# A change to a kernel

A Trainium2 kernel in Tile for eight cores. Each change is traced through the code before it is run; then its result is given, and at the end why.

## The inputs

From the reference program:

~~~python
kernel_name = 'mk_seq_preln_d1_jaxref_r8_c0f5d7'
_drawn_inputs = setup_float32
def setup_float32(seed: int=0):
    np.random.seed(seed)
    _w = jnp.asarray
    def _L0_attn_setup():
        import jax, jax.numpy as jnp
        import numpy as np
        EPS = 1e-08
        def log_g(x):
            return jnp.where(x >= 0, jnp.log(jax.nn.relu(x) + 0.5 + EPS), -jax.nn.softplus(-x) + EPS)
        key = jax.random.key(0)
        k_x, k_w = jax.random.split(key)
        B, S, D, H = (8, 512, 128, 128)
        x_t = jax.random.normal(k_x, (B, S, D), dtype=jnp.float32)
        std = np.sqrt(2.0 / (5.0 * (3 * H)))
        W = jax.random.normal(k_w, (3 * H, D), dtype=jnp.float32) * std
        return {'x_t': x_t, 'W': W}
    _L0_attn_in = _L0_attn_setup()
    def _L0_ffn_setup():
        import jax, jax.numpy as jnp
        import numpy as np
        B, S, D, E, F = (2, 256, 128, 8, 512)
        key = jax.random.key(0)
        k1, k2, k3, k4 = jax.random.split(key, 4)
        x = jax.random.normal(k1, (B, S, D), dtype=jnp.float32)
        gate_w = jax.random.normal(k2, (E, D), dtype=jnp.float32) * 0.02
        w1 = jax.random.normal(k3, (E, D, F), dtype=jnp.float32) * 0.02
        w2 = jax.random.normal(k4, (E, F, D), dtype=jnp.float32) * 0.02
        return {'x': x, 'gate_w': gate_w, 'w1': w1, 'w2': w2}
    _L0_ffn_in = _L0_ffn_setup()
    _d = {'L0_attn_x_t': _L0_attn_in['x_t'], 'L0_attn_W': _L0_attn_in['W'], 'L0_ffn_gate_w': _L0_ffn_in['gate_w'], 'L0_ffn_w1': _L0_ffn_in['w1'], 'L0_ffn_w2': _L0_ffn_in['w2']}
    _x0 = _d['L0_attn_x_t']
    _d['L0_attn_x_t'] = jax.random.normal(jax.random.fold_in(jax.random.key(0), 1), (16, 256, 128), dtype=_x0.dtype)
    del _x0
    return _d
def setup_float32(seed=0):
    import zlib
    import numpy as np
    out = dict(_drawn_inputs(seed))
    spreads = {}
    factors = {}
    for name, (base, spread) in spreads.items():
        noise = np.random.default_rng([zlib.crc32(name.encode()), seed]).standard_normal(out[name].shape)
        drawn = base * np.exp(spread * noise) if base else spread * noise
        out[name] = jnp.asarray(drawn.astype(out[name].dtype))
    for name, factor in factors.items():
        out[name] = (out[name] * factor).astype(out[name].dtype)
    return out
def setup_inputs():
    return {k: jnp.asarray(v).astype(jnp.bfloat16) for k, v in setup_float32(0).items()}
~~~

## The kernel

This version passes the check below.

~~~python
import concourse.bass as bass
from concourse import mybir
from concourse.libnrt import PhysicalAddress
from concourse.replica_groups import get_dma_mask_from_physical, logical_to_physical_core_id
AF = mybir.ActivationFunctionType
OP = mybir.AluOpType
AX = mybir.AxisListType
BF = mybir.dt.bfloat16
F16 = mybir.dt.float16
F32 = mybir.dt.float32
U32 = mybir.dt.uint32
I32 = mybir.dt.int32
ET = mybir.EngineType
B, S, D, E, F = 16, 256, 128, 8, 512
T = 4
C = 64
NS = E * C
NX = D + E + 2
LN_EPS = 1e-05
EPS = 1e-08
def mask_to_root(arm, r):
    base = arm.logical - arm.logical % 8
    node = arm.node_id_4
    return get_dma_mask_from_physical(logical_to_physical_core_id(base + r, node), logical_to_physical_core_id(base, node))
def input_shard_spec():
    return {"L0_attn_x_t": (("core_a", "core_b", "hbm"), None, None)}
def kernel(tc, ins, outs):
    nc = tc.nc
    out = outs[0]
    x_in = ins["L0_attn_x_t"]
    w_in = ins["L0_attn_W"]
    gw_in = ins["L0_ffn_gate_w"]
    w1_in = ins["L0_ffn_w1"]
    w2_in = ins["L0_ffn_w2"]
    with (
        tc.sbuf_pool(name="const", bufs=1) as cp,
        tc.sbuf_pool(name="work", bufs=4) as wp,
        tc.tile_pool(name="psa", bufs=3, space=bass.MemoryType.PSUM) as psa,
        tc.tile_pool(name="psb", bufs=2, space=bass.MemoryType.PSUM) as psb,
        tc.tile_pool(name="psr", bufs=1, space=bass.MemoryType.PSUM) as psr,
        tc.tile_pool(name="psx", bufs=2, space=bass.MemoryType.PSUM) as psx,
    ):
        x = cp.tile([128, 2, 2, D], BF, name="x")
        w = cp.tile([128, 3, D], BF, name="w")
        gw = cp.tile([E, D], BF, name="gw")
        xv = x_in[:, :, :].rearrange("b (p j) d -> b p j d", j=2)
        nc.sync.dma_start(out=x[:, 0], in_=xv[0])
        nc.scalar.dma_start(out=x[:, 1], in_=xv[1])
        nc.sync.dma_start(out=w[:], in_=w_in[:, :].rearrange("(c p) d -> p c d", p=128))
        nc.scalar.dma_start(out=gw[:], in_=gw_in[:, :])
        w1 = cp.tile([128, E, F], BF, name="w1")
        w2 = cp.tile([128, E, 4, D], BF, name="w2")
        for e in range(0, E, 4):
            nc.sync.dma_start(out=w1[:, e : e + 4], in_=w1_in[e : e + 4, :, :].rearrange("e d f -> d e f"))
            nc.sync.dma_start(out=w2[:, e : e + 4], in_=w2_in[e : e + 4, :, :].rearrange("e (p c) d -> p e c d", c=4))
        eps = cp.tile([128, 1], F32, name="eps")
        mhalf = cp.tile([128, 2], F32, name="mhalf")
        onesb = cp.tile([128, 128], BF, name="onesb")
        ident = cp.tile([128, 128], BF, name="ident")
        identh = cp.tile([128, 128], F16, name="identh")
        aug = cp.tile([128, 2, NX], F32, name="aug")
        tri = cp.tile([128, 128], BF, name="tri")
        iota8 = cp.tile([128, 2, E], F32, name="iota8")
        base = cp.tile([1, 2, E], BF, name="base")
        iotas = cp.tile([128, NS], F16, name="iotas")
        iotap = cp.tile([128, 4], F32, name="iotap")
        every = [cp.tile([128, 8, 2, D], BF, name=f"every{b}") for b in range(2)]
        nc.vector.memset(onesb[:], 1.0)
        nc.vector.memset(eps[:], LN_EPS)
        nc.vector.memset(mhalf[:], -0.5)
        for i in range(2):
            nc.vector.memset(aug[:, i, D + E : D + E + 1], (-1.0 if i == 0 else 1.0) / D)
            nc.vector.memset(aug[:, i, D + E + 1 : NX], (-1.0 if i == 0 else 1.0) / D**1.5)
        nc.gpsimd.affine_select(out=ident[:], in_=onesb[:], compare_op=OP.is_equal, fill=0.0, base=0,
                                pattern=[[-1, 128]], channel_multiplier=1)
        nc.gpsimd.affine_select(out=tri[:], in_=onesb[:], compare_op=OP.is_gt, fill=0.0, base=0,
                                pattern=[[1, 128]], channel_multiplier=-1)
        nc.gpsimd.iota(iota8[:], pattern=[[0, 2], [1, E]], base=0, channel_multiplier=0, allow_small_or_imprecise_dtypes=True)
        nc.gpsimd.iota(base[:], pattern=[[0, 2], [C, E]], base=0, channel_multiplier=0, allow_small_or_imprecise_dtypes=True)
        nc.gpsimd.iota(iotas[:], pattern=[[1, NS]], base=0, channel_multiplier=0, allow_small_or_imprecise_dtypes=True)
        nc.gpsimd.iota(iotap[:], pattern=[[2 * C, 4]], base=0, channel_multiplier=1, allow_small_or_imprecise_dtypes=True)
        for b in range(2):
            nc.gpsimd.memset(every[b][:], 0.0)
        wT = cp.tile([128, 3, 128], BF, name="wT")
        st = cp.tile([128, 4, 6], F32, name="st")
        mv = cp.tile([128, 4, 2], F32, name="mv")
        sd = cp.tile([128, 4], F32, name="sd")
        rs = cp.tile([128, 4], F32, name="rs")
        xn = cp.tile([128, 4, D], BF, name="xn")
        xnT = [cp.tile([128, S], BF, name=f"xnT{b}") for b in range(2)]
        sp = [cp.tile([128, 2, S], F32, name=f"sp{b}") for b in range(2)]
        dd = [cp.tile([128, S], F32, name=f"d{b}") for b in range(2)]
        gsum = cp.tile([E, 1], F32, name="gsum")
        gm = cp.tile([E, 1], F32, name="gm")
        gwc = cp.tile([E, D], F32, name="gwc")
        xr = cp.tile([128, 4, 128], F32, name="xr")
        fg = [cp.tile([128, S], F32, name=f"fg{b}") for b in range(2)]
        sh = [cp.tile([128, S], F32, name=f"sh{b}") for b in range(2)]
        gg = [cp.tile([128, S], F32, name=f"gg{b}") for b in range(2)]
        v = [cp.tile([128, S], F32, name=f"v{b}") for b in range(2)]
        hT = [cp.tile([128, S], F32, name=f"hT{b}") for b in range(2)]
        res = [cp.tile([128, 2, D], BF, name=f"res{b}") for b in range(2)]
        m8 = [cp.tile([128, 2, 8], F32, name=f"m8{b}") for b in range(2)]
        i8 = [cp.tile([128, 2, 8], U32, name=f"i8{b}") for b in range(2)]
        mask = [cp.tile([128, 2, E], BF, name=f"mask{b}") for b in range(2)]
        prod = [cp.tile([128, 2, E], F32, name=f"prod{b}") for b in range(2)]
        slot = [cp.tile([128, 2], F32, name=f"slot{b}") for b in range(2)]
        slot16 = [cp.tile([128, 2], F16, name=f"slot16{b}") for b in range(2)]
        nm = [cp.tile([128, 2, 2], F32, name=f"nm{b}") for b in range(2)]
        st2 = [cp.tile([128, 6], F32, name=f"st2{b}") for b in range(2)]
        va = [cp.tile([128, 2, 2], F32, name=f"va{b}") for b in range(2)]
        vs = [cp.tile([128, 2], F32, name=f"vs{b}") for b in range(2)]
        rs2 = [cp.tile([128, 2], F32, name=f"rs2{b}") for b in range(2)]
        xc = [cp.tile([128, 2, D], BF, name=f"xc{b}") for b in range(2)]
        sq = [cp.tile([128, D], F32, name=f"sq{b}") for b in range(2)]
        P = [cp.tile([128, 2, NS], BF, name=f"P{b}") for b in range(2)]
        xs = [[cp.tile([128, NS // 2], BF, name=f"xs{b}{i}") for i in range(2)] for b in range(2)]
        srow = [cp.tile([128, S], F16, name=f"srow{b}") for b in range(2)]
        PT = [[cp.tile([128, S], BF, name=f"PT{b}{q}") for q in range(4)] for b in range(2)]
        warm = cp.tile([128, 1], F32, name="warm")
        def stats(b):
            for j in range(2):
                nc.vector.bn_stats(st[:, 2 * b + j], x[:, b, j])
            for j in range(2):
                nc.vector.bn_aggr(mv[:, 2 * b + j], st[:, 2 * b + j])
            bs = slice(2 * b, 2 * b + 2)
            nc.scalar.activation(sd[:, bs], mv[:, bs, 1], AF.Sqrt, bias=eps[:])
        def normed(b):
            bs = slice(2 * b, 2 * b + 2)
            pn = psb.tile([128, 2, 128], BF, tag="pb", name="pn")
            nc.vector.reciprocal(rs[:, bs], sd[:, bs])
            for j in range(2):
                t = 2 * b + j
                nc.vector.tensor_scalar(xn[:, t], x[:, b, j], mv[:, t, 0:1], rs[:, t : t + 1],
                                        op0=OP.subtract, op1=OP.mult)
                nc.tensor.transpose(pn[:, j], xn[:, t], ident[:])
            return pn
        def gates(b, pn):
            nc.vector.tensor_copy(xnT[b][:].rearrange("d (p j) -> d j p", j=2), pn[:])
            g = psa.tile([128, 2, S], F32, tag="pa", name="gfi")
            for c in range(2):
                nc.tensor.matmul(g[:, c], lhsT=wT[:, c], rhs=xnT[b][:], start=True, stop=True)
            nc.scalar.activation(sp[b][:], g[:], AF.Softplus, scale=-1.0)
        def scan(b, gh):
            nc.vector.scalar_tensor_tensor(gg[b][:], gh[:, b], 0.5 + EPS, sh[b][:], op0=OP.add, op1=OP.max)
            nc.vector.scalar_tensor_tensor(v[b][:], fg[b][:], 1.0, gg[b][:], op0=OP.subtract, op1=OP.mult)
            nc.vector.tensor_tensor_scan(hT[b][:], fg[b][:], v[b][:], 0.0, op0=OP.mult, op1=OP.add)
        def add_state(b):
            for j in range(2):
                hj = hT[b][:].rearrange("d (p j) -> d j p", j=2)[:, j]
                nc.tensor.matmul(x1[b][:, j], lhsT=hj, rhs=aug[:, 1], start=False, stop=j == 1)
        def second_norm(b):
            nc.scalar.copy(nm[b][:], x1[b][:, :, D + E : NX])
            nc.scalar.activation(sq[b][:], x1[b][:, 0, 0:D], AF.Square, bias=nm[b][:, 0, 1:2], scale=D**-0.5,
                                 accum_out=va[b][:, 0, 1:2])
            nc.vector.bn_stats(st2[b][:], x1[b][:, 1, 0:D])
            nc.vector.bn_aggr(va[b][:, 1], st2[b][:])
        def centre(b):
            for j in range(2):
                nc.scalar.activation(xc[b][:, j], x1[b][:, j, 0:D], AF.Identity, bias=nm[b][:, j, 0:1])
        def route(b):
            lg = x1[b][:, :, D : D + E]
            for j in range(2):
                nc.vector.max(m8[b][:, j], lg[:, j])
            for j in range(2):
                nc.vector.max_index(i8[b][:, j], m8[b][:, j], lg[:, j])
            nc.vector.tensor_tensor(mask[b][:], iota8[:], i8[b][:, :, 0:1].to_broadcast([128, 2, E]), op=OP.is_equal)
            rk = psr.tile([128, 2, E], F32, tag="pr", name="rk")
            nc.tensor.matmul(rk[:], lhsT=onesb[0:1, :], rhs=base[:], start=True, stop=False)
            nc.tensor.matmul(rk[:, 0], lhsT=tri[:], rhs=mask[b][:, 0], start=False, stop=False)
            nc.tensor.matmul(rk[:, 1], lhsT=onesb[:], rhs=mask[b][:, 0], start=False, stop=False)
            nc.tensor.matmul(rk[:, 1], lhsT=tri[:], rhs=mask[b][:, 1], start=False, stop=True)
            return rk
        def rstd(b):
            nc.vector.tensor_scalar(vs[b][:], va[b][:, :, 1], LN_EPS, None, op0=OP.add)
            nc.gpsimd.tensor_tensor(rs2[b][:], vs[b][:], mhalf[:], op=OP.pow)
        def slots(b, rk):
            nc.vector.tensor_tensor(prod[b][:], mask[b][:], rk[:], op=OP.mult)
            nc.vector.tensor_reduce(slot[b][:], prod[b][:], axis=AX.X, op=OP.add)
            nc.vector.tensor_copy(slot16[b][:], slot[b][:])
            psl = psr.tile([128, 2, 128], F32, tag="pr", name="psl")
            for j in range(2):
                nc.tensor.matmul(psl[:, j], lhsT=slot16[b][:, j : j + 1].to_broadcast([128, 128]), rhs=identh[:], start=True, stop=True)
            return psl
        def sortmat(b):
            for j in range(2):
                nc.vector.tensor_scalar(P[b][:, j], iotas[:], slot[b][:, j : j + 1], rs2[b][:, j : j + 1], op0=OP.is_equal, op1=OP.mult)
        def gather(b):
            pxs = psa.tile([128, NS], F32, tag="pa", name="pxs")
            for j in range(2):
                nc.tensor.matmul(pxs[:], lhsT=xc[b][:, j], rhs=P[b][:, j], start=j == 0, stop=j == 1)
            nc.scalar.copy(xs[b][0][:], pxs[:, 0 : NS // 2])
            nc.vector.tensor_copy(xs[b][1][:], pxs[:, NS // 2 :])
        def slotrow(b, psl):
            nc.scalar.copy(srow[b][:], psl[:].rearrange("p t q -> p (t q)"))
        def unsortmat(b, q):
            nc.vector.tensor_scalar(PT[b][q][:], srow[b][:], iotap[:, q : q + 1], None, op0=OP.is_equal)
        def up(b, q):
            h = psa.tile([128, 2, 4, C], F32, tag="pa", name="h")
            for k in range(2):
                e = 2 * q + k
                for c in range(4):
                    nc.tensor.matmul(h[:, k, c], lhsT=w1[:, e, c::4], rhs=xs[b][e // 4][:, (e % 4) * C : (e % 4 + 1) * C],
                                     start=True, stop=True)
            g = wp.tile([128, 2, 4, C], BF, name="g")
            nc.scalar.activation(g[:], h[:], AF.Gelu)
            return g
        def down(b, q, g):
            o = psb.tile([128, D], F32, tag="pb", name="o")
            for c in range(4):
                for k in range(2):
                    nc.tensor.matmul(o[k * C : (k + 1) * C], lhsT=g[:, k, c], rhs=w2[:, 2 * q + k, c], start=c == 0, stop=c == 3)
            ob = wp.tile([128, D], BF, name="ob")
            nc.vector.tensor_copy(ob[:], o[:])
            return ob
        def back(b, q, ob):
            for j in range(2):
                nc.tensor.matmul(x1[b][:, j, 0:D], lhsT=PT[b][q][:, j * 128 : (j + 1) * 128], rhs=ob[:],
                                 start=False, stop=q == 3 and j == 1, skip_group_check=True)
        with tc.manual_schedule(engines={ET.PE, ET.Activation, ET.DVE}):
            pw = psr.tile([128, 3, 128], BF, tag="pr", name="pw")
            for c in range(3):
                nc.tensor.transpose(pw[:, c], w[:, c], ident[:])
            stats(0)
            stats(1)
            pn0 = normed(0)
            nc.vector.tensor_copy(wT[:], pw[:])
            gates(0, pn0)
            pn1 = normed(1)
            gates(1, pn1)
            gh = psa.tile([128, 2, S], F32, tag="pa", name="gh")
            for b in range(2):
                nc.tensor.matmul(gh[:, b], lhsT=wT[:, 2], rhs=xnT[b][:], start=True, stop=True)
            pxr = psr.tile([128, 4, 128], BF, tag="pr", name="pxr")
            for b in range(2):
                for j in range(2):
                    nc.tensor.transpose(pxr[:, 2 * b + j], x[:, b, j], ident[:])
            nc.vector.tensor_copy(aug[:, 0, 0:D], ident[:])
            nc.vector.tensor_copy(xr[:], pxr[:])
            nc.vector.tensor_reduce(gsum[:], gw[:], axis=AX.X, op=OP.add)
            nc.vector.tensor_tensor(dd[0][:], sp[0][:, 0], sp[0][:, 1], op=OP.subtract)
            nc.vector.tensor_scalar(gm[:], gsum[:], 1.0 / D, None, op0=OP.mult)
            nc.vector.tensor_scalar(gwc[:], gw[:], gm[:], None, op0=OP.subtract)
            pg = psr.tile([128, E], F32, tag="pr", name="pg")
            nc.tensor.transpose(pg[:], gwc[:], aug[0:E, 0, 0:E])
            nc.vector.tensor_tensor(dd[1][:], sp[1][:, 0], sp[1][:, 1], op=OP.subtract)
            nc.vector.tensor_copy(aug[:, 0, D : D + E], pg[:])
            nc.vector.tensor_scalar(aug[:, 1, 0 : D + E], aug[:, 0, 0 : D + E], -1.0, None, op0=OP.mult)
            nc.vector.tensor_copy(identh[:], ident[:])
            x1 = []
            for b in range(2):
                xl = psx.tile([128, 2, NX], F32, tag="px", name="x1")
                for j in range(2):
                    nc.tensor.matmul(xl[:, j], lhsT=xr[:, 2 * b + j], rhs=aug[:, 0], start=j == 0, stop=False)
                x1.append(xl)
            for b in range(2):
                nc.scalar.activation(sh[b][:], gh[:, b], AF.Sigmoid)
                nc.scalar.activation(fg[b][:], dd[b][:], AF.Sigmoid, scale=-1.0)
            nc.scalar.activation(warm[:], eps[:], AF.Gelu)
            scan(0, gh)
            add_state(0)
            scan(1, gh)
            add_state(1)
            second_norm(0)
            rk0 = route(0)
            rstd(0)
            centre(0)
            psl0 = slots(0, rk0)
            second_norm(1)
            centre(1)
            sortmat(0)
            slotrow(0, psl0)
            gather(0)
            rk1 = route(1)
            rstd(1)
            unsortmat(0, 0)
            unsortmat(0, 1)
            g0 = [up(0, 0), up(0, 1)]
            psl1 = slots(1, rk1)
            g0.append(up(0, 2))
            sortmat(1)
            unsortmat(0, 2)
            unsortmat(0, 3)
            o00 = down(0, 0, g0[0])
            g0.append(up(0, 3))
            o01 = down(0, 1, g0[1])
            back(0, 0, o00)
            slotrow(1, psl1)
            gather(1)
            o02 = down(0, 2, g0[2])
            back(0, 1, o01)
            g1 = [up(1, 0)]
            o03 = down(0, 3, g0[3])
            back(0, 2, o02)
            for q in range(4):
                unsortmat(1, q)
            g1.append(up(1, 1))
            back(0, 3, o03)
            nc.vector.tensor_copy(res[0][:], x1[0][:, :, 0:D])
            o10 = down(1, 0, g1[0])
            g1.append(up(1, 2))
            o11 = down(1, 1, g1[1])
            back(1, 0, o10)
            g1.append(up(1, 3))
            o12 = down(1, 2, g1[2])
            back(1, 1, o11)
            back(1, 2, o12)
            o13 = down(1, 3, g1[3])
            back(1, 3, o13)
            nc.vector.tensor_copy(res[1][:], x1[1][:, :, 0:D])
        with tc.collective(replica_groups=[list(range(8))], shared_outs=[every[0][:], every[1][:]], sems=2) as cc:
            sems = cc.sems
            for arm in tc.SwitchCoreId([ET.Pool], n=256):
                me = arm.logical % 8
                if me == 0:
                    total = 0
                    for r in range(1, 8):
                        total += bin(mask_to_root(arm, r)).count("1")
                    cc.wait_entry_barrier(synchronizes=[every[0][:], every[1][:]])
                    for b in range(2):
                        cc.wait_inc(sems[b], total, acquire=[every[b][:]])
                else:
                    root = PhysicalAddress.from_phys(logical_to_physical_core_id(arm.logical - me, arm.node_id_4), node_id=arm.node_id_4)
                    for b in range(2):
                        cc.remote_dma(every[b][:, me], res[b][:], remote_sem=sems[b], pid=root.pnc, routing_id=root.rid,
                                      dma_engine_mask=mask_to_root(arm, me))
        ov = out[:, :, :].rearrange("(r b) (p j) d -> b p r j d", r=8, j=2)
        for b in range(2):
            eng = nc.sync if b == 0 else nc.scalar
            eng.dma_start(out=ov[b][:, 0], in_=res[b][:])
            eng.dma_start(out=ov[b][:, 1:4], in_=every[b][:, 1:4])
            eng.dma_start(out=ov[b][:, 4:8], in_=every[b][:, 4:8])
~~~

## The check

Each version is built for the chip and then run in the instruction-level simulator with its race detector on. The run must end, and the outputs must be finite and agree with the reference within bounds. A version can fail by a data race, a semaphore race, a deadlock, NaN or inf, wrong values, a read of memory that it has not written, or a refusal by the build. The simulator fills memory that was never written with NaN and refuses most reads of bytes that still belong to an earlier tile. Tile gives a tile its slot at its first write; tiles of one tag take their slots in the order in which the code first writes them, while other ready work may be reordered; a deadlock over slots is found when the kernel is built.

## Change 1, to the kernel above

~~~diff
--- before.py
+++ after.py
@@ -15,7 +15,7 @@
 T = 4
 C = 64
 NS = E * C
-NX = D + E + 2
+NX = D + E + 1
 LN_EPS = 1e-05
 EPS = 1e-08
 def mask_to_root(arm, r):
@@ -69,8 +69,7 @@
         nc.vector.memset(eps[:], LN_EPS)
         nc.vector.memset(mhalf[:], -0.5)
         for i in range(2):
-            nc.vector.memset(aug[:, i, D + E : D + E + 1], (-1.0 if i == 0 else 1.0) / D)
-            nc.vector.memset(aug[:, i, D + E + 1 : NX], (-1.0 if i == 0 else 1.0) / D**1.5)
+            nc.vector.memset(aug[:, i, D + E : NX], (-1.0 if i == 0 else 1.0) / D)
         nc.gpsimd.affine_select(out=ident[:], in_=onesb[:], compare_op=OP.is_equal, fill=0.0, base=0,
                                 pattern=[[-1, 128]], channel_multiplier=1)
         nc.gpsimd.affine_select(out=tri[:], in_=onesb[:], compare_op=OP.is_gt, fill=0.0, base=0,
@@ -79,8 +78,6 @@
         nc.gpsimd.iota(base[:], pattern=[[0, 2], [C, E]], base=0, channel_multiplier=0, allow_small_or_imprecise_dtypes=True)
         nc.gpsimd.iota(iotas[:], pattern=[[1, NS]], base=0, channel_multiplier=0, allow_small_or_imprecise_dtypes=True)
         nc.gpsimd.iota(iotap[:], pattern=[[2 * C, 4]], base=0, channel_multiplier=1, allow_small_or_imprecise_dtypes=True)
-        for b in range(2):
-            nc.gpsimd.memset(every[b][:], 0.0)
         wT = cp.tile([128, 3, 128], BF, name="wT")
         st = cp.tile([128, 4, 6], F32, name="st")
         mv = cp.tile([128, 4, 2], F32, name="mv")
@@ -106,13 +103,12 @@
         prod = [cp.tile([128, 2, E], F32, name=f"prod{b}") for b in range(2)]
         slot = [cp.tile([128, 2], F32, name=f"slot{b}") for b in range(2)]
         slot16 = [cp.tile([128, 2], F16, name=f"slot16{b}") for b in range(2)]
-        nm = [cp.tile([128, 2, 2], F32, name=f"nm{b}") for b in range(2)]
-        st2 = [cp.tile([128, 6], F32, name=f"st2{b}") for b in range(2)]
+        nm = [cp.tile([128, 2], F32, name=f"nm{b}") for b in range(2)]
+        st2 = [cp.tile([128, 2, 6], F32, name=f"st2{b}") for b in range(2)]
         va = [cp.tile([128, 2, 2], F32, name=f"va{b}") for b in range(2)]
         vs = [cp.tile([128, 2], F32, name=f"vs{b}") for b in range(2)]
         rs2 = [cp.tile([128, 2], F32, name=f"rs2{b}") for b in range(2)]
         xc = [cp.tile([128, 2, D], BF, name=f"xc{b}") for b in range(2)]
-        sq = [cp.tile([128, D], F32, name=f"sq{b}") for b in range(2)]
         P = [cp.tile([128, 2, NS], BF, name=f"P{b}") for b in range(2)]
         xs = [[cp.tile([128, NS // 2], BF, name=f"xs{b}{i}") for i in range(2)] for b in range(2)]
         srow = [cp.tile([128, S], F16, name=f"srow{b}") for b in range(2)]
@@ -121,59 +117,57 @@
         def stats(b):
             for j in range(2):
                 nc.vector.bn_stats(st[:, 2 * b + j], x[:, b, j])
+        def spread(b):
             for j in range(2):
                 nc.vector.bn_aggr(mv[:, 2 * b + j], st[:, 2 * b + j])
             bs = slice(2 * b, 2 * b + 2)
             nc.scalar.activation(sd[:, bs], mv[:, bs, 1], AF.Sqrt, bias=eps[:])
-        def normed(b):
+        def inverse(b):
             bs = slice(2 * b, 2 * b + 2)
-            pn = psb.tile([128, 2, 128], BF, tag="pb", name="pn")
             nc.vector.reciprocal(rs[:, bs], sd[:, bs])
-            for j in range(2):
-                t = 2 * b + j
-                nc.vector.tensor_scalar(xn[:, t], x[:, b, j], mv[:, t, 0:1], rs[:, t : t + 1],
-                                        op0=OP.subtract, op1=OP.mult)
-                nc.tensor.transpose(pn[:, j], xn[:, t], ident[:])
-            return pn
+        def normed(b, j, eng, pn):
+            t = 2 * b + j
+            eng.tensor_scalar(xn[:, t], x[:, b, j], mv[:, t, 0:1], rs[:, t : t + 1], op0=OP.subtract, op1=OP.mult)
+            nc.tensor.transpose(pn[:, j], xn[:, t], ident[:])
         def gates(b, pn):
             nc.vector.tensor_copy(xnT[b][:].rearrange("d (p j) -> d j p", j=2), pn[:])
             g = psa.tile([128, 2, S], F32, tag="pa", name="gfi")
             for c in range(2):
                 nc.tensor.matmul(g[:, c], lhsT=wT[:, c], rhs=xnT[b][:], start=True, stop=True)
             nc.scalar.activation(sp[b][:], g[:], AF.Softplus, scale=-1.0)
-        def scan(b, gh):
+        def drive(b, gh):
             nc.vector.scalar_tensor_tensor(gg[b][:], gh[:, b], 0.5 + EPS, sh[b][:], op0=OP.add, op1=OP.max)
+        def weigh(b):
             nc.vector.scalar_tensor_tensor(v[b][:], fg[b][:], 1.0, gg[b][:], op0=OP.subtract, op1=OP.mult)
+        def scan(b):
             nc.vector.tensor_tensor_scan(hT[b][:], fg[b][:], v[b][:], 0.0, op0=OP.mult, op1=OP.add)
         def add_state(b):
             for j in range(2):
                 hj = hT[b][:].rearrange("d (p j) -> d j p", j=2)[:, j]
                 nc.tensor.matmul(x1[b][:, j], lhsT=hj, rhs=aug[:, 1], start=False, stop=j == 1)
-        def second_norm(b):
-            nc.scalar.copy(nm[b][:], x1[b][:, :, D + E : NX])
-            nc.scalar.activation(sq[b][:], x1[b][:, 0, 0:D], AF.Square, bias=nm[b][:, 0, 1:2], scale=D**-0.5,
-                                 accum_out=va[b][:, 0, 1:2])
-            nc.vector.bn_stats(st2[b][:], x1[b][:, 1, 0:D])
-            nc.vector.bn_aggr(va[b][:, 1], st2[b][:])
-        def centre(b):
-            for j in range(2):
-                nc.scalar.activation(xc[b][:, j], x1[b][:, j, 0:D], AF.Identity, bias=nm[b][:, j, 0:1])
         def route(b):
             lg = x1[b][:, :, D : D + E]
+            nc.vector.bn_stats(st2[b][:, 0], x1[b][:, 0, 0:D])
             for j in range(2):
                 nc.vector.max(m8[b][:, j], lg[:, j])
+            nc.vector.bn_stats(st2[b][:, 1], x1[b][:, 1, 0:D])
             for j in range(2):
                 nc.vector.max_index(i8[b][:, j], m8[b][:, j], lg[:, j])
+            for j in range(2):
+                nc.vector.bn_aggr(va[b][:, j], st2[b][:, j])
             nc.vector.tensor_tensor(mask[b][:], iota8[:], i8[b][:, :, 0:1].to_broadcast([128, 2, E]), op=OP.is_equal)
+            nc.vector.tensor_scalar(vs[b][:], va[b][:, :, 1], LN_EPS, None, op0=OP.add)
+            nc.gpsimd.tensor_tensor(rs2[b][:], vs[b][:], mhalf[:], op=OP.pow)
             rk = psr.tile([128, 2, E], F32, tag="pr", name="rk")
             nc.tensor.matmul(rk[:], lhsT=onesb[0:1, :], rhs=base[:], start=True, stop=False)
             nc.tensor.matmul(rk[:, 0], lhsT=tri[:], rhs=mask[b][:, 0], start=False, stop=False)
             nc.tensor.matmul(rk[:, 1], lhsT=onesb[:], rhs=mask[b][:, 0], start=False, stop=False)
             nc.tensor.matmul(rk[:, 1], lhsT=tri[:], rhs=mask[b][:, 1], start=False, stop=True)
             return rk
-        def rstd(b):
-            nc.vector.tensor_scalar(vs[b][:], va[b][:, :, 1], LN_EPS, None, op0=OP.add)
-            nc.gpsimd.tensor_tensor(rs2[b][:], vs[b][:], mhalf[:], op=OP.pow)
+        def centre(b):
+            nc.scalar.copy(nm[b][:], x1[b][:, :, D + E])
+            for j in range(2):
+                nc.scalar.activation(xc[b][:, j], x1[b][:, j, 0:D], AF.Identity, bias=nm[b][:, j : j + 1])
         def slots(b, rk):
             nc.vector.tensor_tensor(prod[b][:], mask[b][:], rk[:], op=OP.mult)
             nc.vector.tensor_reduce(slot[b][:], prod[b][:], axis=AX.X, op=OP.add)
@@ -186,11 +180,18 @@
             for j in range(2):
                 nc.vector.tensor_scalar(P[b][:, j], iotas[:], slot[b][:, j : j + 1], rs2[b][:, j : j + 1], op0=OP.is_equal, op1=OP.mult)
         def gather(b):
-            pxs = psa.tile([128, NS], F32, tag="pa", name="pxs")
-            for j in range(2):
-                nc.tensor.matmul(pxs[:], lhsT=xc[b][:, j], rhs=P[b][:, j], start=j == 0, stop=j == 1)
-            nc.scalar.copy(xs[b][0][:], pxs[:, 0 : NS // 2])
-            nc.vector.tensor_copy(xs[b][1][:], pxs[:, NS // 2 :])
+            for i in range(2):
+                pxs = psa.tile([128, NS // 2], F32, tag="pa", name="pxs")
+                for j in range(2):
+                    nc.tensor.matmul(pxs[:], lhsT=xc[b][:, j], rhs=P[b][:, j, i * 256 : (i + 1) * 256], start=j == 0, stop=j == 1)
+                if i == 0:
+                    nc.scalar.copy(xs[b][i][:], pxs[:])
+                else:
+                    nc.vector.tensor_copy(xs[b][i][:], pxs[:])
+        def busy(n):
+            pb = psb.tile([128, 512], F32, tag="pb", name="busy")
+            for _ in range(n):
+                nc.tensor.matmul(pb[:], lhsT=ident[:], rhs=x[:].rearrange("p b j d -> p (b j d)"), start=True, stop=True)
         def slotrow(b, psl):
             nc.scalar.copy(srow[b][:], psl[:].rearrange("p t q -> p (t q)"))
         def unsortmat(b, q):
@@ -221,32 +222,39 @@
             pw = psr.tile([128, 3, 128], BF, tag="pr", name="pw")
             for c in range(3):
                 nc.tensor.transpose(pw[:, c], w[:, c], ident[:])
+            pn = [psb.tile([128, 2, 128], BF, tag="pb", name="pn") for b in range(2)]
             stats(0)
+            spread(0)
             stats(1)
-            pn0 = normed(0)
-            nc.vector.tensor_copy(wT[:], pw[:])
-            gates(0, pn0)
-            pn1 = normed(1)
-            gates(1, pn1)
-            gh = psa.tile([128, 2, S], F32, tag="pa", name="gh")
-            for b in range(2):
-                nc.tensor.matmul(gh[:, b], lhsT=wT[:, 2], rhs=xnT[b][:], start=True, stop=True)
+            inverse(0)
+            spread(1)
+            nc.scalar.copy(wT[:], pw[:])
+            normed(0, 0, nc.vector, pn[0])
+            normed(0, 1, nc.vector, pn[0])
+            inverse(1)
+            normed(1, 0, nc.gpsimd, pn[1])
+            normed(1, 1, nc.vector, pn[1])
+            gates(0, pn[0])
+            gates(1, pn[1])
             pxr = psr.tile([128, 4, 128], BF, tag="pr", name="pxr")
             for b in range(2):
                 for j in range(2):
                     nc.tensor.transpose(pxr[:, 2 * b + j], x[:, b, j], ident[:])
+            gh = psa.tile([128, 2, S], F32, tag="pa", name="gh")
+            for b in range(2):
+                nc.tensor.matmul(gh[:, b], lhsT=wT[:, 2], rhs=xnT[b][:], start=True, stop=True)
+            nc.vector.tensor_reduce(gsum[:], gw[:], axis=AX.X, op=OP.add)
             nc.vector.tensor_copy(aug[:, 0, 0:D], ident[:])
+            nc.vector.tensor_scalar(gm[:], gsum[:], 1.0 / D, None, op0=OP.mult)
+            nc.vector.tensor_copy(identh[:], ident[:])
+            nc.vector.tensor_scalar(gwc[:], gw[:], gm[:], None, op0=OP.subtract)
             nc.vector.tensor_copy(xr[:], pxr[:])
-            nc.vector.tensor_reduce(gsum[:], gw[:], axis=AX.X, op=OP.add)
-            nc.vector.tensor_tensor(dd[0][:], sp[0][:, 0], sp[0][:, 1], op=OP.subtract)
-            nc.vector.tensor_scalar(gm[:], gsum[:], 1.0 / D, None, op0=OP.mult)
-            nc.vector.tensor_scalar(gwc[:], gw[:], gm[:], None, op0=OP.subtract)
             pg = psr.tile([128, E], F32, tag="pr", name="pg")
             nc.tensor.transpose(pg[:], gwc[:], aug[0:E, 0, 0:E])
-            nc.vector.tensor_tensor(dd[1][:], sp[1][:, 0], sp[1][:, 1], op=OP.subtract)
+            nc.vector.tensor_tensor(dd[0][:], sp[0][:, 0], sp[0][:, 1], op=OP.subtract)
             nc.vector.tensor_copy(aug[:, 0, D : D + E], pg[:])
             nc.vector.tensor_scalar(aug[:, 1, 0 : D + E], aug[:, 0, 0 : D + E], -1.0, None, op0=OP.mult)
-            nc.vector.tensor_copy(identh[:], ident[:])
+            nc.vector.tensor_tensor(dd[1][:], sp[1][:, 0], sp[1][:, 1], op=OP.subtract)
             x1 = []
             for b in range(2):
                 xl = psx.tile([128, 2, NX], F32, tag="px", name="x1")
@@ -257,22 +265,27 @@
                 nc.scalar.activation(sh[b][:], gh[:, b], AF.Sigmoid)
                 nc.scalar.activation(fg[b][:], dd[b][:], AF.Sigmoid, scale=-1.0)
             nc.scalar.activation(warm[:], eps[:], AF.Gelu)
-            scan(0, gh)
+            drive(0, gh)
+            weigh(0)
+            drive(1, gh)
+            scan(0)
+            weigh(1)
+            busy(3)
             add_state(0)
-            scan(1, gh)
+            busy(1)
+            scan(1)
             add_state(1)
-            second_norm(0)
+            busy(1)
             rk0 = route(0)
-            rstd(0)
             centre(0)
+            busy(1)
             psl0 = slots(0, rk0)
-            second_norm(1)
+            sortmat(0)
+            busy(1)
+            rk1 = route(1)
             centre(1)
-            sortmat(0)
             slotrow(0, psl0)
             gather(0)
-            rk1 = route(1)
-            rstd(1)
             unsortmat(0, 0)
             unsortmat(0, 1)
             g0 = [up(0, 0), up(0, 1)]
~~~

### Trace

1. The diff, in its order.
   - `NX` falls from 138 to 137, which changes `aug` and the `x1` tiles. The two memsets per half become one at column 136.
   - The `nc.gpsimd.memset(every[b][:], 0.0)` loop goes.
   - `nm` becomes [128, 2], `st2` becomes [128, 2, 6], and `sq` goes.
   - `stats` is split into `stats`/`spread`. `normed` is split into `inverse`/`normed`, with an engine argument. `scan` is split into `drive`/`weigh`/`scan`.
   - `second_norm` and `rstd` fold into `route`. `centre` takes over the copy into `nm`.
   - `gather` uses two `pxs` tiles of tag `pa`. `busy` adds a tag `pb` tile.
   - The head is reordered: both `pn` tiles up front, `wT` copied on ScalarE, one `xn` tile on GpSimd, `pxr` before `gh`.
   - The middle is reordered: `route(1)` comes before `slotrow(0, psl0)`.

2. `NX`. One `x1` tile is 2*137*4 = 1096 bytes, inside a 2048-byte bank. The `aug` columns are 0:128 identity, 128:136 gate and 136 the mean. Column 136 holds -1/128 in half 0 and +1/128 in half 1. `aug[:, 1, 0 : D + E]` is the negation of half 0, so column 136 is minus the mean of the columns 0:128. `nm` copies `x1[b][:, :, D + E]`, a [128, 2] view, and the bias is `nm[b][:, j : j + 1]`. The shapes agree.

3. Variance. For j=0 and j=1, `bn_stats` writes `st2[b][:, j]` and `bn_aggr` writes `va[b][:, j]` as (mean, variance). `vs` reads `va[b][:, :, 1]` after both. The removed Square path computed the same population variance for j=0. `rs2` comes from GpSimd with SBUF operands only, and `sortmat` reads it later. Values hold.

4. Head order. On VectorE: stats 0, aggregate 0, stats 1, `inverse(0)` (needs Sqrt 0), aggregate 1, two `normed`, `inverse(1)`. On ScalarE: Sqrt 0, Sqrt 1, copy of `wT`. Sqrt 1 needs aggregate 1, which needs only Sqrt 0 before it, so no cycle forms. `normed(1, 0, nc.gpsimd, ...)` takes `x`, `mv`, `rs` and `xn`, all SBUF. The Trainium skill bars GpSimd from PSUM, and no operand there is in PSUM. `rs[:, 2:4]` is written by `inverse(1)` first.

5. Are the two `pn` tiles a slot problem? Tag `pb` has two slots, and pn[0] and pn[1] take one each at their transposes. Each is freed by its copy in `gates`. The first `busy` comes later and reuses pn[0]'s slot. Its tile is 512*4 = 2048 bytes, one bank. `x[:].rearrange(...)` gives 2*2*128 = 512 bf16 columns against a bf16 `ident`. Its matmuls are all on TensorE with `start=True`, and no reader exists, so its release follows its last matmul. The later `o` tiles get slots in turn.

6. PSUM banks: 3 + 2 + 1 + 2 = 8, each tile at most one bank (`gfi` is 2*256*4 = 2048). The `busy` matmuls sit between groups in `x1` banks, but in other banks, so no `has_written` bit of `x1` is cleared. The new `pxs` tiles of 1024 bytes each have a bank and their own start/stop pair. Tag `pa`: `gfi` 0, `gfi` 1 and `gh` fill three slots; `pxs` 0 and 1 take the first two after Softplus, and the first `h` takes `gh`'s, freed by `drive(1)`.

7. Tag `pr` has one slot, in order pw, pxr, pg, rk0, psl0, rk1, psl1. Does `rk1`, first written inside `route(1)`, block on `psl0`, whose reader `slotrow(0, psl0)` is written later? TensorE holds at `rk1`'s first matmul until `slotrow(0)` on ScalarE ends. ScalarE has `centre(1)` ahead of it, which needs `x1[1]` from `add_state(1)`, earlier on TensorE than `rk1`. `slotrow(0)` needs `psl0`, also earlier on TensorE. VectorE's part of `route(1)` does not wait for `rk1`. The wait is satisfied by work that does not depend on it, so per-engine orders give no cycle. A manual schedule holding one total order across engines would stall; the printed code names only a set of engines.

8. Middle order. `drive(1)` needs `sh[1]`; `fg[1]` needs `dd[1]`, written on VectorE before the `x1` matmuls. `identh` is written before `psl`, `aug[0:E, 0, 0:E]` before the `pg` transpose, and `xr` before `x1`. VectorE and ScalarE both read `x1[0]`; Tile orders same-bank pairs. Closed.

9. The removed memset. Who writes `every` now? Only `cc.remote_dma(every[b][:, me], res[b][:], ...)`, issued in the arms with `me` 1 to 7 and aimed at the root. On core 0, slices 1 to 7 receive data, and `cc.wait_inc(sems[b], total, acquire=[every[b][:]])` comes before the reads. Slice 0 is never read. Root is sound, and the entry barrier still covers it.

10. Now core 1, core 4 and core 7. Nothing sends to them: the destination pid is always `root.pnc`. The tail has no guard by core: `eng.dma_start(out=ov[b][:, 1:4], in_=every[b][:, 1:4])` and the 4:8 copy run on every core. Each reads 7*2*128*2 = 3584 bytes per partition and per b. Earlier those bytes were zeros from the memset; now no instruction writes them on those cores.

11. Does it matter? The non-root output was already partial, since zeros stood there, so the compared values come from the root. A comparison limited to the root would miss NaN in the other cores' copies. The stated check, however, counts a read of memory that the version has not written, and 14 slices on each of seven cores are read so, on every schedule. The code has no other writer to close this.

12. Weighing: the arithmetic, banks and new engine operands hold. The `rk1` slot order is possible trouble only under a total order. The unguarded output copies of `every` on cores 1 to 7 are certain. The forecast is a read of never-written memory there, with doubt about whether the simulator objects to a plain copy on cores whose output is not compared.

Verdict before the run: it reads memory that it has not written, or goes out of bounds (chance of passing: 37 in 100).

### Result

The version read memory that it had not written, or went out of bounds.

~~~text
concourse.bass_interp.WorkerFailure: Worker process crashed during simulation: 2 (exit code 1), 8 (exit code 1)
Worker 2 raised RuntimeError: Attempt to read data for sbuf tensor every0_136 (id: 22) accessed memory that's uninitialized
(The other workers' errors are in this exception's `raised`, and on stderr.)
~~~

## Trying a fix

Steps 9 to 11 found it. The message's tensor every0_136 is every[0]: workers 2 and 8 crashed, and worker 2's RuntimeError names its uninitialized read. The unguarded copies of every[b][:, 1:4] and [:, 4:8] run where no remote_dma lands, since the change dropped the nc.gpsimd.memset loop; restoring it supplies both tiles' bytes.

~~~diff
--- before.py
+++ after.py
@@ -79,4 +79,6 @@
         nc.gpsimd.iota(iotas[:], pattern=[[1, NS]], base=0, channel_multiplier=0, allow_small_or_imprecise_dtypes=True)
         nc.gpsimd.iota(iotap[:], pattern=[[2 * C, 4]], base=0, channel_multiplier=1, allow_small_or_imprecise_dtypes=True)
+        for b in range(2):
+            nc.gpsimd.memset(every[b][:], 0.0)
         wT = cp.tile([128, 3, 128], BF, name="wT")
         st = cp.tile([128, 4, 6], F32, name="st")
~~~

The loop writes every byte of both tiles on all cores before the output copies, as in the passing kernel. The collective names both `every` tiles in `shared_outs`, so the zeros precede the remote writes. No tile is added and SBUF totals stay. The remaining risk is a fault in the reordered middle that the crash hid. Steps 5 to 7 argue that the slots and banks there close. Chance of passing: 85 in 100.

The patched version passed the check.

The run confirms that writing `every` on all cores ends the refused read, and that the reordered middle passes; the patched version was not run on a chip. The patch cures the fault and adds no order beyond what the passing kernel had, but gives up the change's removal of the memset and also zeroes slice 0, which no copy reads. Guarding the 1:4 and 4:8 copies by core would also remove the read, but it would leave those parts of `out` unwritten on the other seven cores; that was not tried.

## Why change 1 failed

The case turns on the rule that a DMA's read of SBUF memory which the version has not written fails, whether or not the output made from it is compared. The rule comes from the stated check. Before the change, the zeros written on every core protected the tail copies on the seven cores that receive nothing.

On a chip the root's data would be right and the others would likely copy out stale SBUF bytes; not run.

The trace in hindsight. The forecast named the right failure. Steps 9 and 10 decided it, and their byte count holds: 7*2*128*2 = 3584 per partition for each `b`. Step 11's view that the compared values come from the root was a guess on an unprinted comparison. The patched version passes with zeros and each core's own `res` on the others, which supports it. Step 12's doubt, whether the simulator objects to a plain copy, is settled by the message. Step 7's possible stall over `rk1` was left open on an unseen order; the patched version keeps those lines and passes, so that doubt closes.

To carry over. When a memset of a gather buffer is removed from a kernel where only one core receives, list each core's writers of that buffer against each unguarded copy that reads it.
